# A change to a kernel

A Trainium2 kernel in raw Bass. Each change is traced through the code before it is run; then its result is given, and at the end why.

## The inputs

From the reference program:

~~~python
kernel_name = 'mk_seq_preln_d1_jaxref_r8_3dfc24'
~~~

The reference program's inputs, by name, type and shape:

~~~text
L0_attn_x: float32 [4, 1024, 256]
L0_attn_Wq: float32 [256, 256]
L0_attn_Wk: float32 [256, 256]
L0_attn_Wv: float32 [256, 256]
L0_attn_Wo: float32 [256, 256]
L0_attn_Wb: float32 [256, 16]
L0_ffn_gate_w: float32 [8, 256]
L0_ffn_w_gate: float32 [8, 256, 176]
L0_ffn_w_up: float32 [8, 256, 176]
L0_ffn_w_down: float32 [8, 176, 256]
L0_ffn_sw_gate: float32 [256, 704]
L0_ffn_sw_up: float32 [256, 704]
L0_ffn_sw_down: float32 [704, 256]
L0_ffn_shared_gate_w: float32 [256, 1]
~~~

## The kernel

This version passes the check below. Parts that the changes do not touch are left out, as marked.

~~~python
from contextlib import ExitStack
import concourse.bass as bass
import numpy as np
from concourse import mybir
from concourse.alu_op_type import AluOpType as ALU
F32 = mybir.dt.float32
BF16 = mybir.dt.bfloat16
F32R = mybir.dt.float32r
ACT = mybir.ActivationFunctionType
AX = mybir.AxisListType.X
P = 128
NB, N, D, H, HD = 4, 1024, 256, 16, 16
CT = 32
NC = N // CT
SUB = 16
NQ = N // P
NG = H // 4
E, I, IS = 8, 176, 704
# ... lines 19 to 21 left out
GP = 4
# ... lines 23 to 33 left out
def flat(ap):
    return ap.rearrange("p a b -> p (a b)")
def bc(ap, axis, n):
    shape = list(ap.shape)
    shape.insert(axis, n)
    return ap.unsqueeze(axis).broadcast_to(shape)
def hold(engine, semaphore, value, held):
    engine.wait_ge(semaphore, value)
    engine.sem_inc(held, 1)
def load_constants(nc, m):
# ... lines 44 to 51 left out
    with nc.Block() as block:
        @block.sync
        def _(sp):
            for k in range(4):
                for b in range(NB):
                    sp.dma_start(m.x[32 * b:32 * b + 32, 8 * k:8 * k + 8, :],
                                 m.x_in[b].rearrange("(c i) d -> i c d", i=CT)[:, 8 * k:8 * k + 8, :]) \
                        .then_inc(m.x_loaded[k], 16)
        @block.scalar
        def _(act):
            for dst, src in loads:
                act.dma_start(dst, src).then_inc(m.const_loaded, 16)
            act.wait_ge(m.ln_ready, NC + 2)
            nc.scalar.activation(m.rstd[:], m.rstd[:], ACT.Sqrt).then_inc(m.ln_sqrt, 1)
        @block.vector
        def _(dve):
# ... lines 68 to 83 left out
def projections(nc, m):
    bank = m.bank
    with nc.Block() as block:
        @block.vector
        def _(dve):
            with dve.Fori(0, NC // 2) as cc:
                for u in range(2):
# ... lines 91 to 99 left out
                    for w in range(2):
                        cos = bc(m.cosq[:, bass.ds(c, 1), :].rearrange("p a e -> p (a e)"), 1, 2 * H)
                        sin = bc(m.sinq[:, bass.ds(c, 1), :].rearrange("p a e -> p (a e)"), 1, 2 * H)
                        nc.vector.tensor_tensor(m.rc[:, u, :, w, :], qk[:, :, w, :], cos, ALU.mult).then_inc(m.p_rot, 1)
                        nc.vector.tensor_tensor(m.rs[:, u, :, w, :], qk[:, :, 1 - w, :], sin, ALU.mult).then_inc(m.p_rot, 1)
        @block.gpsimd
        def _(pool):
            with pool.Fori(0, NC // 2) as cc:
                for u in range(2):
                    c = cc * 2 + u
                    pool.wait_ge(m.p_rot, 4 * c + 9)
                    for i in range(2):
                        out = (m.q[:, bass.ds(c, 1), :] if i == 0 else m.kv[:, bass.ds(c, 1), 0, :]) \
                            .rearrange("p a (h w e) -> p (a h) w e", h=H, w=2)
                        hs = slice(H * i, H * i + H)
                        for w, op in ((0, ALU.subtract), (1, ALU.add)):
                            last = nc.gpsimd.tensor_tensor(
                                out[:, :, w, :], m.rc[:, u, hs, w, :], m.rs[:, u, hs, w, :], op)
                    last.then_inc(m.p_rope, 1)
        @block.tensor
        def _(pe):
            with pe.Fori(0, NC // 2) as cc:
                for u in range(2):
                    c = cc * 2 + u
                    pe.wait_ge(m.p_xn, c + 1)
                    pe.wait_ge(m.p_xte, c + 1)
# ... lines 126 to 128 left out
                    last.then_inc(m.p_xt, 1)
                    pe.wait_ge(m.p_xte, c + 2)
                    pe.wait_ge(m.p_rot, 4 * c + 1)
                    pe.wait_ge(m.p_v, c + 1)
# ... lines 133 to 140 left out
        def _(act):
            with act.Fori(0, NC // 2) as cc:
                for u in range(2):
                    c = cc * 2 + u
                    act.wait_ge(m.p_xt, c + 2)
                    nc.scalar.copy(flat(m.xnt[:, u, :, :]), bank(0)[:, 0:D]).then_inc(m.p_xte, 1)
                    act.wait_ge(m.p_qk, c + 1)
                    nc.scalar.copy(m.kv[:, bass.ds(c, 1), 1, :].rearrange("p a d -> p (a d)"), bank(4)[:, 0:D])
                    nc.scalar.copy(m.beta[:, bass.ds(c, 1), :].rearrange("p a h -> p (a h)"),
                                   bank(4)[:, D:D + H]).then_inc(m.p_v, 1)
def normalise_keys(nc, m):
    k_all = m.kv[:, :, 0, :].rearrange("p c (h e) -> p c h e", h=H)
    with nc.Block() as block:
        @block.vector
        def _(dve):
            nc.vector.tensor_scalar(m.q[:, :, :], m.q[:, :, :], HD ** -0.5, None, ALU.mult).then_inc(m.k_q, 1)
            sq = m.sq[:].rearrange("p c (h e) -> p c h e", h=H)
            for j in range(4):
                cs = slice(8 * j, 8 * j + 8)
                nc.vector.tensor_tensor(m.sq[:, cs, :], m.kv[:, cs, 0, :], m.kv[:, cs, 0, :],
                                        ALU.mult).then_inc(m.k_sq, 1)
            for j in range(4):
                cs = slice(8 * j, 8 * j + 8)
                dve.wait_ge(m.k_sq, j + 1)
                nc.vector.tensor_reduce(m.rn[:, cs, :], sq[:, cs], AX, ALU.add).then_inc(m.k_ss, 1)
            dve.wait_ge(m.k_ss, 4)
            nc.vector.tensor_scalar(m.rn[:], m.rn[:], 1e-6, None, ALU.add).then_inc(m.k_ss, 1)
# ... lines 168 to 170 left out
            nc.vector.tensor_scalar(m.beta[:], m.beta[:], 1.0, None, ALU.add).then_inc(m.k_beta, 1)
            dve.wait_ge(m.k_beta, 1)
            nc.vector.reciprocal(m.beta[:], m.beta[:]).then_inc(m.k_beta, 1)
            dve.wait_ge(m.k_beta, 2)
            nc.vector.tensor_scalar(m.beta[:], m.beta[:], 2.0, None, ALU.mult).then_inc(m.k_beta, 1)
            dve.wait_ge(m.k_ss, 6)
            for j in range(4):
                cs = slice(8 * j, 8 * j + 8)
                for c in range(8 * j, 8 * j + 8):
                    last = nc.vector.tensor_tensor(k_all[:, c], k_all[:, c], bc(m.rn[:, c, :], 2, HD), ALU.mult)
                last.then_inc(m.k_norm, 1)
            dve.wait_ge(m.k_beta, 3)
            for s in range(2):
                nc.vector.tensor_scalar(m.beta_half[:, s, :], m.beta[:].rearrange("p c h -> p (c h)"),
                                        m.rowmask[:, s:s + 1], None, ALU.mult).then_inc(m.k_beta, 1)
            nc.vector.transpose(m.beta_lane[:], m.beta[:].rearrange("p c h -> p (c h)")).then_inc(m.k_lane, 1)
            dve.wait_ge(m.k_lane, 1)
            nc.vector.tensor_scalar(m.beta_lane[:], m.beta_lane[:], -1.0, None, ALU.mult).then_inc(m.k_lane, 1)
        @block.scalar
        def _(act):
            act.wait_ge(m.k_ss, 5)
            nc.scalar.activation(m.rn[:], m.rn[:], ACT.Sqrt).then_inc(m.k_sqrt, 1)
            nc.scalar.activation(m.beta[:], m.beta[:], ACT.Exp, scale=-1.0).then_inc(m.k_sqrt, 1)
        @block.gpsimd
        def _(pool):
            pool.wait_ge(m.k_beta, 3)
            for j in range(4):
                pool.wait_ge(m.k_norm, j + 1)
                for c in range(8 * j, 8 * j + 8):
                    last = nc.gpsimd.tensor_tensor(
                        m.sq[:, c, :].rearrange("p (h e) -> p h e", h=H), k_all[:, c],
                        bc(m.beta[:, c, :], 2, HD), ALU.mult)
                last.then_inc(m.k_kb, 1)
        @block.sync
        def _(sp):
            sp.wait_ge(m.k_q, 1)
            sp.dma_start(m.q_dram, m.q[:]).then_inc(m.k_stored, 16)
            for j in range(4):
# ... lines 209 to 426 stand in the diff
                        dve.wait_ge(m.r_vo, 2 * c + s + 1)
                        split = "p (k j e) -> p k j e"
                        nc.vector.tensor_tensor(
# ... lines 430 to 446 stand in the diff
    for k in range(3):
        out = stack[:, :, :, term[k][0], :]
        source = x if k == 0 else rest
        if n:
            hold(pool, done, base + n, held)
        pool.tensor_copy(out, source).then_inc(done, 1)
        n += 1
        hold(pool, done, base + n, held)
        if k < 2:
            pool.tensor_tensor(rest, source, out, ALU.subtract).then_inc(done, 1)
            n += 1
        for t in term[k][1:]:
            pool.tensor_copy(stack[:, :, :, t, :], out).then_inc(done, 1)
# ... lines 460 to 472 left out
def attention(nc, m):
    bank, bank16 = m.bank, m.bank16
    def everywhere(engine, iteration):
        iteration(-1, NG - 2, False, True)
        iteration(-1, NG - 1, True, True)
        with engine.Fori(0, NB - 1) as seq:
            for g in range(NG):
                iteration(seq, g, True, True)
        for g in range(NG):
            iteration(NB - 1, g, g < NG - 1, g < NG - 2)
# ... lines 483 to 488 left out
    sums = flat(m.psum[:, 4:6, :])
    with nc.Block() as block:
        @block.sync
        def _(sp):
            def load(buffers, seq):
                for i in buffers:
                    dst, src = ((m.kn, m.kb_dram), (m.qn, m.q_dram), (m.vn2, m.v_dram))[i]
# ... lines 496 to 499 left out
            def iteration(seq, g, maxima, operands):
# ... lines 501 to 507 left out
                if g == 0:
                    sp.dma_start(m.xres[:], m.x_seq[:, bass.ds(seq * NQ, NQ), :]).then_inc(m.o_x, 16)
# ... lines 510 to 517 left out
                if g == NG - 1 and not (isinstance(seq, int) and seq < 0):
                    for t in range(NQ):
                        sp.wait_ge(m.o_x1, seq * NQ + t + 2)
# ... lines 521 to 529 left out
        def _(pool):
            def iteration(seq, g, maxima, operands):
                unit = seq * NG + g
                if maxima:
# ... lines 534 to 538 left out
                    nc.gpsimd.tensor_copy(
                        m.vg[:, (g + 1) % 2, :, :, 0:HD],
                        m.vn2[:, :, HD * h:HD * h + 64].rearrange("p t (j e) -> p t j e", j=4)).then_inc(m.v_vg, 1)
# ... lines 542 to 557 left out
        def _(pe):
            def iteration(seq, g, maxima, operands):
                unit = seq * NG + g
                now, after, later = 4 * g, 4 * ((g + 1) % NG), 4 * ((g + 2) % NG)
                first = isinstance(seq, int) and seq < 0
# ... lines 563 to 576 left out
                def values(kt, i):
                    piece, pair = divmod(i, 2)
# ... lines 579 to 616 left out
                def fill(n):
# ... lines 618 to 620 left out
                    done = (unit + 2) * NG
# ... lines 622 to 684 left out
        def _(act):
            def iteration(seq, g, maxima, operands):
                unit = seq * NG + g
                first = isinstance(seq, int) and seq < 0
# ... lines 689 to 708 left out
        def _(dve):
# ... lines 710 to 754 left out
            def iteration(seq, g, maxima, operands):
                unit = seq * NG + g
                if maxima:
                    maxima_of(unit + 1)
                if operands:
                    for n in range(NG, FILLS):
                        dve.wait_ge(m.a_t, (unit + 2) * FILLS + n + 1)
                        copy_operand(nc.vector.tensor_copy, m.ks, g, n).then_inc(m.a_ke, 1)
                if not isinstance(seq, int) or seq >= 0:
                    dve.wait_ge(m.v_o, unit * NQ + NQ + 2)
                    nc.vector.tensor_copy(m.ot[:, g, :], sums).then_inc(m.v_read, 1)
                    if g == NG - 1:
                        output(seq)
# ... lines 768 to 772 left out
def second_norm(nc, m):
    bank = m.bank
# ... lines 775 to 791 left out
    parts = [[w[:, i, k, :] for i in range(2)] for w in (m.wg, m.wu_ffn) for k in range(2)]
# ... lines 793 to 800 left out
    with nc.Block() as block:
        @block.sync
        def _(sp):
# ... lines 804 to 819 left out
        def _(act):
# ... lines 821 to 849 left out
        def _(dve):
# ... lines 851 to 883 left out
        def _(pe):
# ... lines 885 to 903 left out
def router(nc, m):
    NT = NB * NQ
    le, ex, gate = m.lg[:, :, 0:E], m.ex[:], m.lg[:, :, E]
    with nc.Block() as block:
        @block.vector
        def _(dve):
# ... lines 910 to 948 left out
        def _(act):
            act.wait_ge(m.t_dve, 2)
            nc.scalar.activation(ex, ex, ACT.Exp).then_inc(m.t_exp, 1)
            nc.scalar.activation(gate, gate, ACT.Exp, scale=-1.0).then_inc(m.t_exp, 1)
        @block.tensor
        def _(pe):
            pe.wait_ge(m.t_dve, 5 + 8 + 5 + 5 + 5)
            for t in range(NT):
                last = nc.tensor.transpose(m.bank16(t // 8)[0:3 * (E + 1), P * (t % 8):P * (t % 8) + P],
                                           m.cparts[:, t].rearrange("p r e -> p (r e)"), m.ident16[:])
                if t % 8 == 7:
                    last.then_inc(m.t_turn, 1)
def experts(nc, m):
    bank = m.bank
# ... lines 963 to 965 left out
    with nc.Block() as block:
        @block.sync
        def _(sp):
# ... lines 969 to 971 left out
            def group(s, u, more):
# ... lines 973 to 978 left out
                sp.dma_start(m.out_seq[:, bass.ds(s * 4, 4), :], m.xg[:, 0]).then_inc(m.e_st, 16)
# ... lines 980 to 988 left out
        def _(pool):
            def split(s, ss, u, first):
                hold(pool, m.e_xt[u], ss * 16 + 16, m.held_pool)
                if not first:
                    hold(pool, m.e_g, s * NI - NI, m.held_pool)
                nc.gpsimd.tensor_copy(m.xtp[:, u, 0], m.xt[:, u]).then_inc(m.e_parts, 1)
                hold(pool, m.e_parts, s * 2 + 1, m.held_pool)
                nc.gpsimd.tensor_tensor(m.xtp[:, u, 1], m.xt[:, u], m.xtp[:, u, 0].bitcast(F32), ALU.subtract) \
                    .then_inc(m.e_parts, 1)
            for u in range(2):
                split(u, 0, u, True)
            with pool.Fori(1, NTG // 2) as ss:
                for u in range(2):
                    split(ss * 2 + u, ss, u, False)
        @block.tensor
        def _(pe):
# ... lines 1005 to 1037 left out
        def _(act):
            with act.Fori(0, NTG) as s:
                for n in range(NI):
                    act.wait_ge(m.e_g, s * NI + n + 1)
                    act.wait_ge(m.e_h, before(s, n) + 1)
                    nc.scalar.activation(m.sg[:, n % 2, :], bank(3 * (n % 2))[:], ACT.Silu).then_inc(m.e_s, 1)
        @block.vector
        def _(dve):
            with dve.Fori(0, NTG) as s:
                for n in range(NI):
                    dve.wait_ge(m.e_s, s * NI + n + 1)
                    nc.vector.tensor_tensor(m.sg[:, n % 2, :], m.sg[:, n % 2, :], bank(3 * (n % 2) + 1)[:],
                                            ALU.mult).then_inc(m.e_t, 1)
                    dve.wait_ge(m.e_t, s * NI + n + 1)
                    nc.vector.tensor_tensor(m.hw[:, n % 2], m.sg[:, n % 2, :], bank(3 * (n % 2) + 2)[:],
                                            ALU.mult).then_inc(m.e_h, 1)
# ... lines 1054 to 1061 left out
                for i in range(2):
                    x = flat(m.xg[:, 0, 2 * i:2 * i + 2, :])
                    nc.vector.tensor_tensor(x, bank(6 + i)[:], x, ALU.add).then_inc(m.e_y, 1)
def layer(nc, ins, consts, out):
# ... lines 1066 to 1073 left out
        return nc.dram_tensor(name, shape, dt, kind="Internal").ap()
    m.q_dram = dram("q_dram", [P, NC, D])
    m.kb_dram = dram("kb_dram", [P, NC, D])
    m.v_dram = dram("v_dram", [P, NC, D])
    m.x1_dram = dram("x1_dram", [P, NB * NQ, D])
    m.xt_dram = dram("xt_dram", [P, NTG, 2, TG])
    m.max_dram = dram("max_dram", [12, N], BF16)
    with ExitStack() as whole:
        def sems(names):
            return [whole.enter_context(nc.semaphore(name)) for name in names.split()]
        m.const_loaded, m.const_done, m.ln_ready, m.ln_sqrt, m.ln_done, m.bn_done = sems("const_loaded const_done ln_ready ln_sqrt ln_done bn_done")
        m.p_xn, m.p_xt, m.p_xte, m.p_qk, m.p_rot, m.p_rope, m.p_v = sems("p_xn p_xt p_xte p_qk p_rot p_rope p_v")
# ... lines 1086 to 1092 stand in the diff
        m.a_ke, = sems("a_ke")
        m.m_max, m.m_s, m.m_part, m.m_t, m.m_rows, m.m_out, m.m_in = sems("m_max m_s m_part m_t m_rows m_out m_in")
        m.v_read, m.v_vg, m.v_exp, m.v_s, m.v_o = sems("v_read v_vg v_exp v_s v_o")
        m.o_x, m.o_x1, m.o_st, m.o_n, m.o_t, m.o_te, m.o_tt = sems("o_x o_x1 o_st o_n o_t o_te o_tt")
        m.o_mm, m.o_bn = sems("o_mm o_bn")
        m.f_gate, m.f_pad, m.f_const, m.f_xn, m.f_ln, m.f_sqrt = sems("f_gate f_pad f_const f_xn f_ln f_sqrt")
        m.f_t, m.f_lg, m.f_lge, m.f_te, m.f_high, m.f_low = sems("f_t f_lg f_lge f_te f_high f_low")
        m.t_dve, m.t_exp, m.t_turn, m.t_out = sems("t_dve t_exp t_turn t_out")
        m.e_st, m.e_x, m.e_y, m.e_h, m.e_g, m.e_d, m.e_t = sems("e_st e_x e_y e_h e_g e_d e_t")
# ... lines 1102 to 1110 stand in the diff
        m.f_x = sems("f_x0 f_x1")
        m.f_xs = sems("f_xs0 f_xs1")
        m.f_w = sems("f_w0 f_w1")
        m.e_xt = sems("e_xt0 e_xt1")
        m.psum = whole.enter_context(nc.psum_tensor("psum", [P, 8, 512], F32))[:]
        m.bank = lambda i: m.psum[:, i, :]
        m.bank16 = lambda i: m.psum[:, i, :].bitcast(BF16)
        def sb(stack, name, shape, dt=F32):
            return stack.enter_context(nc.sbuf_tensor(name, shape, dt))[:]
        m.ident = sb(whole, "ident", [P, P])
        m.ident16 = sb(whole, "ident16", [P, P], BF16)
        m.mv = sb(whole, "mv", [P, NC, 2])
# ... lines 1123 to 1125 left out
        with ExitStack() as first:
            m.q = sb(first, "q", [P, NC, D])
            m.kv = sb(first, "kv", [P, NC, 2, D])
            m.beta = sb(first, "beta", [P, NC, H])
            m.beta_half = sb(first, "beta_half", [P, 2, NC * H])
            m.beta_lane = sb(first, "beta_lane", [P, NC // 2, 2 * H])
            m.rowmask = sb(first, "rowmask", [P, 2])
            m.pairmask = sb(first, "pairmask", [P, 34])
            with ExitStack() as stack:
                m.x = sb(stack, "x", [P, NC, D])
                m.cosq = sb(stack, "cosq", [P, NC, 8])
                m.sinq = sb(stack, "sinq", [P, NC, 8])
                m.w_in = sb(stack, "w_in", [P, 2, 3 * D + H])
                m.stats = sb(stack, "stats", [P, NC, 6])
                m.xn = sb(stack, "xn", [P, 2, D])
                m.xnt = sb(stack, "xnt", [P, 2, 2, P])
                m.rc = sb(stack, "rc", [P, 2, 2 * H, 2, 8])
                m.rs = sb(stack, "rs", [P, 2, 2 * H, 2, 8])
                m.rn = sb(stack, "rn", [P, NC, H])
                m.sq = m.x
                load_constants(nc, m)
# ... lines 1147 to 1177 stand in the diff
            m.vn2 = sb(stack, "vn2", [P, NQ, D])
            m.rest = sb(stack, "rest", [P, NQ, 4, HD])
            m.stage_k = sb(stack, "stage_k", [P, 2, NQ, 4, TERMS, HD], BF16)
            m.stage_q = sb(stack, "stage_q", [P, 2, NQ, 4, TERMS, HD], BF16)
            m.ks = sb(stack, "ks", [P, H, N], BF16)
            m.qs = sb(stack, "qs", [P, H, N], BF16)
            m.wo = sb(stack, "wo", [P, 2, D])
            m.masks = sb(stack, "masks", [P, 2, P])
            m.mask_qk = sb(stack, "mask_qk", [P, P], BF16)
            m.mask_kq = sb(stack, "mask_kq", [P, P], BF16)
            m.nmax = sb(stack, "nmax", [P, 2, NQ, 4])
            m.mparts = sb(stack, "mparts", [P, NQ, 3, 4], BF16)
            m.mrows = sb(stack, "mrows", [12, N], BF16)
            m.rsum = sb(stack, "rsum", [P, 2, H])
# ... lines 1192 to 1198 left out
        with ExitStack() as stack:
# ... lines 1200 to 1203 left out
            m.ct = sb(stack, "ct", [3 * (E + 1), NB * N], BF16)
            m.xg = sb(stack, "xg", [P, 2, 4, D])
            with ExitStack() as inner:
# ... lines 1207 to 1228 left out
def constants():
# ... lines 1230 to 1233 left out
    pair = np.zeros((P, 34), np.float32)
# ... lines 1235 to 1270 left out
~~~

## The check

Each version is built for the chip and then run in the instruction-level simulator with its race detector on. The run must end, and the outputs must be finite and agree with the reference within bounds. A version can fail by a data race, a semaphore race, a deadlock, NaN or inf, wrong values, a read of memory that it has not written, or a refusal by the build. The simulator fills memory that was never written with NaN and refuses most reads of bytes that still belong to an earlier tile.

## Change 1, to the kernel above

~~~diff
--- before.py
+++ after.py
@@ -209,218 +209,250 @@
                 sp.wait_ge(m.k_kb, j + 1)
                 sp.dma_start(m.kb_dram[:, 8 * j:8 * j + 8, :], m.sq[:, 8 * j:8 * j + 8, :]).then_inc(m.k_stored, 16)
             sp.wait_ge(m.k_stored, 16 * 5)
-def triangular_inverses(nc, m):
+PT = 2 * GP
+ROW_STEPS = 4
+WHOLE_ROWS = 8
+SLOTS = GP + WHOLE_ROWS + 2 * (SUB - 1 - WHOLE_ROWS) + 2
+def delta_rule(nc, m):
     bank = m.bank
-    solve_steps = 2 + 4 * (SUB - 1)
+    def everywhere(engine, iteration, prelude):
+        iteration(-2, False, False, True)
+        iteration(-1, False, True, True)
+        prelude()
+        with engine.Fori(0, NC // PT - 2) as p:
+            iteration(p, True, True, True)
+        iteration(NC // PT - 2, True, True, False)
+        iteration(NC // PT - 1, True, False, False)
+    def nothing():
+        pass
     with nc.Block() as block:
         @block.gpsimd
         def _(pool):
-            with pool.Fori(0, NC // 2 // GP) as gg:
-                for i in range(2 * GP):
-                    c = gg * (2 * GP) + i
-                    hold(pool, m.g_kt, c + 1, m.held_pool)
-                    nc.gpsimd.tensor_copy(m.kc[:], m.kv[:, bass.ds(c, 1), 0, :].rearrange("p a d -> p (a d)")) \
-                        .then_inc(m.g_kc, 1)
-                hold(pool, m.x_back, gg * GP + GP + 1, m.held_pool)
-                nc.gpsimd.tensor_copy(m.xt[:, bass.ds(gg * GP, GP), :], m.xb[:]).then_inc(m.x_copy, 1)
+            def keys(c):
+                hold(pool, m.g_kt, c + 1, m.held_pool)
+                nc.gpsimd.tensor_copy(m.kc[:], m.kv[:, bass.ds(c, 1), 0, :].rearrange("p a d -> p (a d)")) \
+                    .then_inc(m.g_kc, 1)
+            def steps(p, i, recur, gram, more):
+                c = p * PT + i
+                if recur:
+                    for s in range(2):
+                        pool.wait_ge(m.r_ds, 2 * c + s + 1)
+                        nc.gpsimd.tensor_tensor(
+                            m.kb[:, s].rearrange("p (h e) -> p h e", h=H),
+                            m.kv[:, bass.ds(c, 1), 0, :].rearrange("p a (h e) -> p (a h) e", h=H),
+                            bc(m.beta_half[:, s, bass.ds(c * H, H)], 2, HD), ALU.mult).then_inc(m.r_kb, 1)
+                if gram:
+                    keys(c + 2 * PT)
+                if recur:
+                    if more:
+                        pool.wait_ge(m.r_wu_mm, c + 1)
+                        fetch(p, i + 2)
+                    for s in range(2):
+                        hold(pool, m.r_vn, 2 * c + s + 1, m.held_pool)
+                        if s == 0:
+                            hold(pool, m.r_v, c + 1, m.held_pool)
+                        nc.gpsimd.tensor_tensor(m.vt[:, s], m.vn[:, s], m.rowmask[:, s:s + 1].broadcast_to([P, D]),
+                                                ALU.mult).then_inc(m.r_vo, 1)
+                    hold(pool, m.r_vo, 2 * c + 4, m.held_pool)
+                    nc.gpsimd.tensor_tensor(m.v[:, bass.ds(c, 1), :].rearrange("p a d -> p (a d)"), m.vt[:, 0],
+                                            m.vt[:, 1], ALU.add).then_inc(m.r_v, 1)
+            def fetch(p, i):
+                c, u, g = p * PT + i, i % 2, i % PT // 2
+                if g == 0:
+                    hold(pool, m.x_back, p * GP + (i // PT) * GP + GP, m.held_pool)
+                x_t = m.xb[:, g].rearrange("p (i u h) -> p u h i", i=32, u=2)
+                nc.gpsimd.tensor_copy(m.xc[:, u], x_t[:, u]).then_inc(m.r_xc, 1)
+                nc.gpsimd.tensor_copy(m.kvc[:, u], m.kv[:, bass.ds(c, 1), :, :].rearrange("p a w d -> p (a w) d")) \
+                    .then_inc(m.r_xc, 1)
+            def iteration(p, recur, solve, gram):
+                for i in range(PT):
+                    steps(p, i, recur, gram, solve or i < PT - 2)
+            def prelude():
+                fetch(0, 0)
+                fetch(0, 1)
+            everywhere(pool, iteration, prelude)
         @block.tensor
         def _(pe):
-            with pe.Fori(0, NC) as c:
+            def turn_keys(c):
                 pe.wait_ge(m.g_kc, c + 1)
                 pe.wait_ge(m.g_kt1, c + 1)
                 for k in range(2):
-                    last = nc.tensor.transpose(bank(0)[:, k * P:(k + 1) * P], m.kc[:, k * P:(k + 1) * P], m.ident[:])
+                    last = nc.tensor.transpose(bank(4)[:, (2 + k) * P:(3 + k) * P], m.kc[:, k * P:(k + 1) * P],
+                                               m.ident[:])
                 last.then_inc(m.g_kt, 1)
+            def gram_matrices(c):
                 pe.wait_ge(m.g_kt2, 2 * c + 2)
                 hold(pe, m.g_out, 2 * c + 1, m.held)
                 for k in range(2):
                     for b in range(NB):
                         for j in range(4):
                             r = slice(32 * j, 32 * j + 32)
-                            out = bank(4 + j)[32 * b:32 * b + 32, 64 * k:64 * k + 64].rearrange("p (s t) -> p s t", s=2)
+                            f = slice(P + 64 * k, P + 64 * k + 64)
+                            out = bank(4 + j)[32 * b:32 * b + 32, f].rearrange("p (s t) -> p s t", s=2)
                             last = nc.tensor.matmul(out, m.kt1[r, k, 32 * b:32 * b + 32],
                                                     m.kt2[r, :, k, 32 * b:32 * b + 32], start=True, stop=True)
                 last.then_inc(m.g_mm, 1)
+            def heads_wu(u, hs):
+                for h in hs:
+                    for b in range(NB):
+                        r = slice(32 * b, 32 * b + 32)
+                        last = nc.tensor.matmul(bank(b)[r, 32 * h:32 * h + 32].rearrange("p (w e) -> p w e", w=2),
+                                                m.xc[r, u, h, :], m.kvc[r, u, :, HD * h:HD * h + HD],
+                                                start=True, stop=True)
+                return last
+            def transpose_w(c, u):
+                pe.wait_ge(m.r_wu, 4 * c + 4)
+                for k in range(2):
+                    last = nc.tensor.transpose(bank(0)[:, k * P:(k + 1) * P], m.wu[:, u, 0, k * P:(k + 1) * P],
+                                               m.ident[:])
+                last.then_inc(m.r_wt_mm, 1)
+            def steps(p, i, gram, more):
+                c, u = p * PT + i, i % 2
+                pe.wait_ge(m.r_wt, c + 1)
+                parts = [range(0, 6), range(6, 11), range(11, 16)]
+                for s in range(2):
+                    hold(pe, m.r_s, 2 * c + s + 1, m.held)
+                    for b in range(NB):
+                        for k in range(2):
+                            for j in range(4):
+                                r = slice(32 * j, 32 * j + 32)
+                                last = nc.tensor.matmul(bank(4 + j)[32 * b:32 * b + 32, 32 * k:32 * k + 32],
+                                                        m.wt[r, u, k, 32 * b:32 * b + 32], m.s[r, b, k, :],
+                                                        start=True, stop=True)
+                    last.then_inc(m.r_ws, 1)
+                    if more:
+                        if s == 0:
+                            hold(pe, m.r_xc, 2 * c + 4, m.held)
+                        last = heads_wu(1 - u, parts[2 * s])
+                        if s == 1:
+                            last.then_inc(m.r_wu_mm, 1)
+                    pe.wait_ge(m.r_vn, 2 * c + s + 1)
+                    hold(pe, m.r_kb, 2 * c + s + 1, m.held)
+                    for k in range(2):
+                        for j in range(4):
+                            for b in range(NB):
+                                r = slice(32 * b, 32 * b + 32)
+                                f = slice(k * P + 32 * j, k * P + 32 * j + 32)
+                                last = nc.tensor.matmul(bank(4 + b)[32 * j:32 * j + 32, 64 + 32 * k:96 + 32 * k],
+                                                        m.kb[r, s, f], m.vn[r, s, f], start=True, stop=True)
+                    last.then_inc(m.r_ds, 1)
+                    if s == 0 and gram:
+                        turn_keys(c + 2 * PT)
+                    if s == 0 and more:
+                        heads_wu(1 - u, parts[1])
+                if more:
+                    transpose_w(c + 1, 1 - u)
+                if gram:
+                    gram_matrices(c + 2 * PT)
+            def iteration(p, recur, solve, gram):
+                for i in range(PT):
+                    if recur:
+                        steps(p, i, gram, solve or i < PT - 1)
+                    else:
+                        turn_keys(p * PT + i + 2 * PT)
+                        gram_matrices(p * PT + i + 2 * PT)
+            def prelude():
+                pe.wait_ge(m.r_xc, 2)
+                heads_wu(0, range(H)).then_inc(m.r_wu_mm, 1)
+                transpose_w(0, 0)
+            everywhere(pe, iteration, prelude)
         @block.scalar
         def _(act):
-            with act.Fori(0, NC // 2) as g:
-                for u in range(2):
-                    c = g * 2 + u
-                    act.wait_ge(m.g_kt, c + 2)
-                    act.wait_ge(m.g_mm, c + 1)
-                    nc.scalar.copy(flat(m.kt1[:]), bank(0)[:, 0:D]).then_inc(m.g_kt1, 1)
-                    act.wait_ge(m.g_kt1, c + 2)
-                    for s in range(2):
-                        nc.scalar.activation(flat(m.kt2[:, s, :, :]), flat(m.kt1[:]), ACT.Copy,
-                                             scale=m.pairmask[:, 32 + s:33 + s]).then_inc(m.g_kt2, 1)
-                    act.wait_ge(m.g_mm, c + 2)
-                    if u == 0:
-                        act.wait_ge(m.g_tr, g + 1)
-                    for k in range(2):
-                        src = m.psum[:, 4:8, 64 * k:64 * k + 64].rearrange("p j (s t) -> p j s t", s=2)
-                        dst = m.gs[:].rearrange("p (t u k j s) -> p u k j s t", t=32, u=2, k=2, j=4)[:, u, k]
-                        nc.scalar.copy(dst, src).then_inc(m.g_out, 1)
-        @block.vector
-        def _(dve):
-            xl = m.xl[:].rearrange("p g (i k) -> p g i k", i=32)
-            gram = m.gram[:].rearrange("p (j i) -> p i j", j=32)
-            with dve.Fori(0, NC // 2 // GP) as gg:
-                n = 0
-                base = gg * solve_steps
-                dve.wait_ge(m.x_back, gg * GP + 1)
-                nc.vector.memset(m.xl[:], 0.0).then_inc(m.solve, 1)
-                n += 1
-                dve.wait_ge(m.solve, base + n)
-                nc.vector.memset(m.xl[:, :, 0:1024:33], 1.0).then_inc(m.solve, 1)
-                n += 1
-                for g in range(GP):
-                    dve.wait_ge(m.g_out, gg * (4 * GP) + g * 4 + 5)
-                    dve.wait_ge(m.g_an, gg * (2 * GP) + 2 * g + 1)
-                    nc.vector.transpose(m.gram[:], m.gs[:]).then_inc(m.g_tr, 1)
-                    dve.wait_ge(m.g_tr, gg * GP + g + 2)
-                    beta = m.beta_lane[:, bass.ds(gg * GP + g, 1), :].rearrange("p a j -> p (a j)")
-                    for s in range(2):
-                        r = slice(SUB * s, SUB * s + SUB)
-                        nc.vector.tensor_tensor(m.an[:, s, g], gram[:, r, r], bc(beta[:, r], 1, SUB),
-                                                ALU.mult).then_inc(m.g_an, 1)
-                dve.wait_ge(m.g_an, gg * (2 * GP) + 2 * GP + 1)
-                for i in range(1, SUB):
-                    for s in range(2):
-                        dve.wait_ge(m.solve, base + n - s)
-                        r = slice(SUB * s, SUB * s + i)
-                        nc.vector.tensor_tensor(m.prod[:, s, :, 0:i, 0:i], bc(m.an[:, s, :, i, 0:i], 2, i),
-                                                xl[:, :, r, r].rearrange("p g j k -> p g k j"),
-                                                ALU.mult).then_inc(m.solve, 1)
-                        n += 1
-                    for s in range(2):
-                        dve.wait_ge(m.solve, base + n - 1)
-                        nc.vector.tensor_reduce(xl[:, :, SUB * s + i, SUB * s:SUB * s + i],
-                                                m.prod[:, s, :, 0:i, 0:i], AX, ALU.add).then_inc(m.solve, 1)
-                        n += 1
-                assert n == solve_steps
-                dve.wait_ge(m.solve, base + n)
-                dve.wait_ge(m.x_copy, gg + 1)
-                for g in range(GP):
-                    nc.vector.transpose(m.xb[:, g, :], m.xl[:, g, :]).then_inc(m.x_back, 1)
-def recurrence(nc, m):
-    bank = m.bank
-    def heads_wu(pe, u, hs):
-        for h in hs:
-            for b in range(NB):
-                r = slice(32 * b, 32 * b + 32)
-                last = nc.tensor.matmul(bank(b)[r, 32 * h:32 * h + 32].rearrange("p (w e) -> p w e", w=2),
-                                        m.xc[r, u, h, :], m.kvc[r, u, :, HD * h:HD * h + HD],
-                                        start=True, stop=True)
-        return last
-    def transpose_w(pe, c, u):
-        pe.wait_ge(m.r_wu, 4 * c + 4)
-        for k in range(2):
-            last = nc.tensor.transpose(bank(0)[:, k * P:(k + 1) * P], m.wu[:, u, 0, k * P:(k + 1) * P], m.ident[:])
-        last.then_inc(m.r_wt_mm, 1)
-    def steps(pe, c, u, more):
-        pe.wait_ge(m.r_wt, c + 1)
-        if more:
-            pe.wait_ge(m.r_xc, 2 * c + 4)
-        parts = [range(0, 6), range(6, 11), range(11, 16)]
-        for s in range(2):
-            hold(pe, m.r_s, 2 * c + s + 1, m.held)
-            for b in range(NB):
+            def keys(c):
+                act.wait_ge(m.g_kt, c + 2)
+                act.wait_ge(m.g_mm, c + 1)
+                nc.scalar.copy(flat(m.kt1[:]), bank(4)[:, 2 * P:4 * P]).then_inc(m.g_kt1, 1)
+                act.wait_ge(m.g_kt1, c + 2)
+                for s in range(2):
+                    nc.scalar.activation(flat(m.kt2[:, s, :, :]), flat(m.kt1[:]), ACT.Copy,
+                                         scale=m.pairmask[:, 32 + s:33 + s]).then_inc(m.g_kt2, 1)
+            def gram_out(i):
                 for k in range(2):
-                    for j in range(4):
-                        r = slice(32 * j, 32 * j + 32)
-                        last = nc.tensor.matmul(bank(4 + j)[32 * b:32 * b + 32, 32 * k:32 * k + 32],
-                                                m.wt[r, u, k, 32 * b:32 * b + 32], m.s[r, b, k, :],
-                                                start=True, stop=True)
-            last.then_inc(m.r_ws, 1)
-            if more:
-                last = heads_wu(pe, 1 - u, parts[2 * s])
-                if s == 1:
-                    last.then_inc(m.r_wu_mm, 1)
-            pe.wait_ge(m.r_vn, 2 * c + s + 1)
-            hold(pe, m.r_kb, 2 * c + s + 1, m.held)
-            for k in range(2):
-                for j in range(4):
-                    for b in range(NB):
-                        r = slice(32 * b, 32 * b + 32)
-                        f = slice(k * P + 32 * j, k * P + 32 * j + 32)
-                        last = nc.tensor.matmul(bank(4 + b)[32 * j:32 * j + 32, 64 + 32 * k:96 + 32 * k],
-                                                m.kb[r, s, f], m.vn[r, s, f], start=True, stop=True)
-            last.then_inc(m.r_ds, 1)
-            if more and s == 0:
-                heads_wu(pe, 1 - u, parts[1])
-        if more:
-            transpose_w(pe, c + 1, 1 - u)
-    with nc.Block() as block:
-        @block.gpsimd
-        def _(pool):
-            def fetch(g, u):
-                x_t = m.xt[:, bass.ds(g, 1), :].rearrange("p a (i u h) -> p a u h i", i=32, u=2)
-                nc.gpsimd.tensor_copy(m.xc[:, u], x_t[:, 0, u]).then_inc(m.r_xc, 1)
-            def body(g, u, more):
-                c = g * 2 + u
-                for s in range(2):
-                    pool.wait_ge(m.r_ds, 2 * c + s + 1)
-                    nc.gpsimd.tensor_tensor(
-                        m.kb[:, s].rearrange("p (h e) -> p h e", h=H),
-                        m.kv[:, bass.ds(c, 1), 0, :].rearrange("p a (h e) -> p (a h) e", h=H),
-                        bc(m.beta_half[:, s, bass.ds(c * H, H)], 2, HD), ALU.mult).then_inc(m.r_kb, 1)
-                if more:
-                    pool.wait_ge(m.r_wu_mm, c + 1)
-                    fetch(g + 1, u)
-                    nc.gpsimd.tensor_copy(m.kvc[:, u], m.kv[:, bass.ds(c + 2, 1), :, :].rearrange("p a w d -> p (a w) d")) \
-                        .then_inc(m.r_xc, 1)
-                for s in range(2):
-                    hold(pool, m.r_vn, 2 * c + s + 1, m.held_pool)
-                    if s == 0:
-                        hold(pool, m.r_v, c + 1, m.held_pool)
-                    nc.gpsimd.tensor_tensor(m.vt[:, s], m.vn[:, s], m.rowmask[:, s:s + 1].broadcast_to([P, D]),
-                                            ALU.mult).then_inc(m.r_vo, 1)
-                hold(pool, m.r_vo, 2 * c + 4, m.held_pool)
-                nc.gpsimd.tensor_tensor(m.v[:, bass.ds(c, 1), :].rearrange("p a d -> p (a d)"), m.vt[:, 0], m.vt[:, 1],
-                                        ALU.add).then_inc(m.r_v, 1)
-            for u in range(2):
-                fetch(0, u)
-                nc.gpsimd.tensor_copy(m.kvc[:, u], m.kv[:, u]).then_inc(m.r_xc, 1)
-            with pool.Fori(0, NC // 2 - 1) as g:
-                for u in range(2):
-                    body(g, u, True)
-            for u in range(2):
-                body(NC // 2 - 1, u, False)
-        @block.tensor
-        def _(pe):
-            pe.wait_ge(m.r_xc, 2)
-            heads_wu(pe, 0, range(H)).then_inc(m.r_wu_mm, 1)
-            transpose_w(pe, 0, 0)
-            with pe.Fori(0, NC // 2 - 1) as g:
-                for u in range(2):
-                    steps(pe, g * 2 + u, u, True)
-            for u in range(2):
-                steps(pe, NC - 2 + u, u, u == 0)
-        @block.scalar
-        def _(act):
-            def body(c, u, first=False):
+                    src = m.psum[:, 4:8, P + 64 * k:P + 64 * k + 64].rearrange("p j (s t) -> p j s t", s=2)
+                    dst = m.gs[:, i // 2].rearrange("p (t u k j s) -> p u k j s t", t=32, u=2, k=2, j=4)[:, i % 2, k]
+                    nc.scalar.copy(dst, src).then_inc(m.g_out, 1)
+            def w_and_u(c, u):
                 act.wait_ge(m.r_wu_mm, c + 1)
-                if not first:
-                    act.wait_ge(m.r_vn, 2 * c - 2)
                 for b in range(NB):
                     r = slice(32 * b, 32 * b + 32)
                     nc.scalar.copy(m.wu[r, u].rearrange("p w (h e) -> p w h e", h=H),
                                    bank(b)[r, :].rearrange("p (h w e) -> p w h e", h=H, w=2)).then_inc(m.r_wu, 1)
                 act.wait_ge(m.r_wt_mm, c + 1)
-                if not first:
-                    act.wait_ge(m.r_ws, 2 * c - 2)
                 nc.scalar.copy(flat(m.wt[:, u]), bank(0)[:, 0:D]).then_inc(m.r_wt, 1)
-            body(0, 0, True)
-            body(1, 1)
-            with act.Fori(1, NC // 2) as g:
-                for u in range(2):
-                    body(g * 2 + u, u)
+            def iteration(p, recur, solve, gram):
+                for i in range(PT):
+                    c = p * PT + i
+                    if gram:
+                        keys(c + 2 * PT)
+                    if recur and (solve or i < PT - 1):
+                        w_and_u(c + 1, 1 - i % 2)
+                    if gram:
+                        act.wait_ge(m.g_mm, c + 2 * PT + 2)
+                        if i % 2 == 0 and not (isinstance(p, int) and p == -2):
+                            act.wait_ge(m.g_tr, (p + 1) * GP + i // 2 + 1)
+                        gram_out(i)
+            def prelude():
+                w_and_u(0, 0)
+            everywhere(act, iteration, prelude)
         @block.vector
         def _(dve):
-            nc.vector.memset(m.s[:], 0.0).then_inc(m.r_s, 1)
-            with dve.Fori(0, NC // 2) as g:
-                for u in range(2):
-                    c = g * 2 + u
+            xl = m.xl[:].rearrange("p g (i k) -> p g i k", i=32)
+            gram_t = m.gram[:].rearrange("p (j i) -> p i j", j=32)
+            def systems(p, g):
+                pair = p * GP + g
+                dve.wait_ge(m.g_out, 4 * pair + 5)
+                dve.wait_ge(m.g_an, 2 * pair + 1)
+                nc.vector.transpose(m.gram[:], m.gs[:, g]).then_inc(m.g_tr, 1)
+                dve.wait_ge(m.g_tr, pair + 1)
+                beta = m.beta_lane[:, bass.ds(pair, 1), :].rearrange("p a j -> p (a j)")
+                for s in range(2):
+                    r = slice(SUB * s, SUB * s + SUB)
+                    nc.vector.tensor_tensor(m.an[:, s, g], gram_t[:, r, r], bc(beta[:, r], 1, SUB),
+                                            ALU.mult).then_inc(m.g_an, 1)
+            def products(p, i):
+                done = p * (ROW_STEPS * (SUB - 1)) + ROW_STEPS * (i - 1)
+                if i == 1:
+                    dve.wait_ge(m.g_an, (p + 1) * (2 * GP) + 1)
+                for s in range(2):
+                    if i > 1:
+                        dve.wait_ge(m.solve, done - 1 + s)
+                    r = slice(SUB * s, SUB * s + i)
+                    nc.vector.tensor_tensor(m.prod[:, s, :, 0:i, 0:i], bc(m.an[:, s, :, i, 0:i], 2, i),
+                                            xl[:, :, r, r].rearrange("p g j k -> p g k j"),
+                                            ALU.mult).then_inc(m.solve, 1)
+            def sums(p, i):
+                done = p * (ROW_STEPS * (SUB - 1)) + ROW_STEPS * (i - 1)
+                for s in range(2):
+                    dve.wait_ge(m.solve, done + 1 + s)
+                    nc.vector.tensor_reduce(xl[:, :, SUB * s + i, SUB * s:SUB * s + i],
+                                            m.prod[:, s, :, 0:i, 0:i], AX, ALU.add).then_inc(m.solve, 1)
+            def back(p, half):
+                if half == 0:
+                    dve.wait_ge(m.solve, (p + 1) * (ROW_STEPS * (SUB - 1)))
+                    if not isinstance(p, int) or p > 0:
+                        dve.wait_ge(m.r_xc, p * (2 * PT))
+                for g in range(half * GP // 2, (half + 1) * GP // 2):
+                    nc.vector.transpose(m.xb[:, g, :], m.xl[:, g, :]).then_inc(m.x_back, 1)
+                if half == 1:
+                    dve.wait_ge(m.x_back, (p + 1) * GP)
+            def solve_slot(p, n):
+                if n < GP:
+                    systems(p, n)
+                elif n < GP + WHOLE_ROWS:
+                    products(p, n - GP + 1)
+                    sums(p, n - GP + 1)
+                elif n < SLOTS - 2:
+                    i, part = divmod(n - GP - WHOLE_ROWS, 2)
+                    (products, sums)[part](p, WHOLE_ROWS + 1 + i)
+                elif n < SLOTS:
+                    back(p, n - (SLOTS - 2))
+            def iteration(p, recur, solve, gram):
+                if not recur:
+                    for n in range(SLOTS if solve else 0):
+                        solve_slot(p + 1, n)
+                    return
+                for i in range(PT):
+                    c, u = p * PT + i, i % 2
                     dve.wait_ge(m.r_wu, 4 * c + 4)
                     for s in range(2):
                         dve.wait_ge(m.r_ws, 2 * c + s + 1)
@@ -430,17 +462,28 @@
                             m.vn[:, s].rearrange(split, k=2, j=4), m.wu[:, u, 1].rearrange(split, k=2, j=4),
                             m.psum[:, 4:8, 0:64].rearrange("p j (k e) -> p k j e", k=2),
                             ALU.subtract).then_inc(m.r_vn, 1)
+                        if solve:
+                            solve_slot(p + 1, 4 * i + 2 * s)
                         dve.wait_ge(m.r_ds, 2 * c + s + 3)
                         nc.vector.tensor_tensor(
                             m.ds[:], m.psum[:, 4:8, 64:128].rearrange("p b (k e) -> p b k e", k=2),
                             bc(bc(m.pairmask[:, 0:32], 1, 2), 1, NB), ALU.mult).then_inc(m.r_dsm, 1)
                         dve.wait_ge(m.r_dsm, 2 * c + s + 1)
                         nc.vector.tensor_tensor(m.s[:], m.s[:], m.ds[:], ALU.add).then_inc(m.r_s, 1)
+                        if solve:
+                            solve_slot(p + 1, 4 * i + 2 * s + 1)
+            nc.vector.memset(m.xl[:], 0.0).then_inc(m.x_clear, 1)
+            dve.wait_ge(m.x_clear, 1)
+            nc.vector.memset(m.xl[:, :, 0:1024:33], 1.0).then_inc(m.x_clear, 1)
+            nc.vector.memset(m.s[:], 0.0).then_inc(m.r_s, 1)
+            dve.wait_ge(m.x_clear, 2)
+            everywhere(dve, iteration, nothing)
         @block.sync
         def _(sp):
-            sp.wait_ge(m.r_v, NC + 1)
-            sp.dma_start(m.v_dram, m.v[:]).then_inc(m.r_stored, 16)
-            sp.wait_ge(m.r_stored, 16)
+            for p in range(NC // PT):
+                sp.wait_ge(m.r_v, PT * (p + 1) + 1)
+                sp.dma_start(m.v_dram[:, PT * p:PT * p + PT, :], m.v[:, PT * p:PT * p + PT, :]).then_inc(m.r_stored, 16)
+            sp.wait_ge(m.r_stored, 16 * (NC // PT))
 def split_and_stack(pool, held, stack, x, rest, parts, done, base):
     term = [[t for t in range(TERMS) if parts[t] == k] for k in range(3)]
     n = 0
@@ -1086,7 +1129,7 @@
         m.k_q, m.k_sq, m.k_ss, m.k_sqrt, m.k_beta, m.k_lane, m.k_norm = sems("k_q k_sq k_ss k_sqrt k_beta k_lane k_norm")
         m.k_kb, m.k_stored = sems("k_kb k_stored")
         m.g_kc, m.g_kt, m.g_kt1, m.g_kt2, m.g_mm, m.g_out, m.g_tr = sems("g_kc g_kt g_kt1 g_kt2 g_mm g_out g_tr")
-        m.solve, m.x_back, m.x_copy, m.g_an, m.held, m.held_sp, m.held_pool = sems("solve x_back x_copy g_an held held_sp held_pool")
+        m.solve, m.x_back, m.x_clear, m.g_an, m.held, m.held_sp, m.held_pool = sems("solve x_back x_clear g_an held held_sp held_pool")
         m.r_xc, m.r_wu_mm, m.r_wu, m.r_wt_mm, m.r_wt, m.r_kb, m.r_ws = sems("r_xc r_wu_mm r_wu r_wt_mm r_wt r_kb r_ws")
         m.r_vn, m.r_ds, m.r_dsm, m.r_s, m.r_vo, m.r_v, m.r_stored = sems("r_vn r_ds r_dsm r_s r_vo r_v r_stored")
         m.a_const, m.a_masks, m.a_vg, m.a_k, m.a_q, m.a_t, m.a_qe = sems("a_const a_masks a_vg a_k a_q a_t a_qe")
@@ -1102,9 +1145,8 @@
         m.e_s, m.e_parts, m.e_high, m.e_low = sems("e_s e_parts e_high e_low")
         m.starts = [
             (m.e_d, 1), (m.e_h, 1), (m.e_st, 1), (m.e_y, 1), (m.g_an, 1), (m.g_kt, 1), (m.g_kt1, 1), (m.g_mm, 1), (m.g_out, 1),
-            (m.g_tr, 1), (m.o_x1, 1), (m.p_rope, 2), (m.p_rot, 5), (m.p_v, 1), (m.p_xt, 1), (m.p_xte, 1),
-            (m.r_ds, 2), (m.r_v, 1), (m.r_vo, 2), (m.v_exp, 2), (m.v_o, 2), (m.v_read, 1), (m.x_back, 1),
-            (m.x_copy, 1),
+            (m.o_x1, 1), (m.p_rope, 2), (m.p_rot, 5), (m.p_v, 1), (m.p_xt, 1), (m.p_xte, 1),
+            (m.r_ds, 2), (m.r_v, 1), (m.r_vo, 2), (m.v_exp, 2), (m.v_o, 2), (m.v_read, 1),
         ]
         m.x_loaded = sems("x_loaded0 x_loaded1 x_loaded2 x_loaded3")
         m.a_loaded = sems("a_loaded0 a_loaded1 a_loaded2")
@@ -1147,31 +1189,26 @@
                 projections(nc, m)
                 normalise_keys(nc, m)
             with ExitStack() as stack:
-                m.xt = sb(stack, "xt", [P, NC // 2, 1024])
-                with ExitStack() as inner:
-                    m.an = sb(inner, "an", [P, 2, GP, SUB, SUB])
-                    m.prod = sb(inner, "prod", [P, 2, GP, SUB - 1, SUB - 1])
-                    m.gs = sb(inner, "gs", [P, 1024])
-                    m.gram = sb(inner, "gram", [P, 1024])
-                    m.kc = sb(inner, "kc", [P, D])
-                    m.kt1 = sb(inner, "kt1", [P, 2, P])
-                    m.kt2 = sb(inner, "kt2", [P, 2, 2, P])
-                    scratch = m.q.rearrange("p c d -> p (c d)")
-                    m.xl, m.xb = (scratch[:, i * GP * 1024:(i + 1) * GP * 1024].rearrange("p (g f) -> p g f", g=GP)
-                                  for i in range(2))
-                    triangular_inverses(nc, m)
-                with ExitStack() as inner:
-                    m.xc = sb(inner, "xc", [P, 2, H, CT])
-                    m.kvc = sb(inner, "kvc", [P, 2, 2, D])
-                    m.wu = sb(inner, "wu", [P, 2, 2, D])
-                    m.wt = sb(inner, "wt", [P, 2, 2, P])
-                    m.kb = sb(inner, "kb", [P, 2, D])
-                    m.vn = sb(inner, "vn", [P, 2, D])
-                    m.vt = sb(inner, "vt", [P, 2, D])
-                    m.s = sb(inner, "s", [P, NB, 2, 32])
-                    m.ds = sb(inner, "ds", [P, NB, 2, 32])
-                    m.v = m.q
-                    recurrence(nc, m)
+                m.xl = sb(stack, "xl", [P, GP, 1024])
+                m.xb = sb(stack, "xb", [P, GP, 1024])
+                m.an = sb(stack, "an", [P, 2, GP, SUB, SUB])
+                m.prod = sb(stack, "prod", [P, 2, GP, SUB - 1, SUB - 1])
+                m.gs = sb(stack, "gs", [P, GP, 1024])
+                m.gram = sb(stack, "gram", [P, 1024])
+                m.kc = sb(stack, "kc", [P, D])
+                m.kt1 = sb(stack, "kt1", [P, 2, P])
+                m.kt2 = sb(stack, "kt2", [P, 2, 2, P])
+                m.xc = sb(stack, "xc", [P, 2, H, CT])
+                m.kvc = sb(stack, "kvc", [P, 2, 2, D])
+                m.wu = sb(stack, "wu", [P, 2, 2, D])
+                m.wt = sb(stack, "wt", [P, 2, 2, P])
+                m.kb = sb(stack, "kb", [P, 2, D])
+                m.vn = sb(stack, "vn", [P, 2, D])
+                m.vt = sb(stack, "vt", [P, 2, D])
+                m.s = sb(stack, "s", [P, NB, 2, 32])
+                m.ds = sb(stack, "ds", [P, NB, 2, 32])
+                m.v = m.q
+                delta_rule(nc, m)
         with ExitStack() as stack:
             m.kn = sb(stack, "kn", [P, NQ, D])
             m.qn = sb(stack, "qn", [P, NQ, D])
~~~

### Trace

1. Hunks in order.
 - `triangular_inverses` and `recurrence` merge into `delta_rule`, run by `everywhere(engine, iteration, prelude)` over periods -2, -1, 0 to 3.
 - Pool: `keys`, `fetch` from `m.xb`, and `kb`/`vt`/`v` interleave. `m.xt` and `x_copy` go.
 - PE: key transposes move from bank 0 to `bank(4)[:, (2 + k) * P:(3 + k) * P]`, columns 256-511. Gram outputs move to columns 128-255 of banks 4-7. `heads_wu` stays in banks 0-3, and the ws/ds matmuls stay in columns 0-63 and 64-127 of banks 4-7.
 - ACT: `keys`, `w_and_u`, `gram_out`. The old waits on `r_vn` and `r_ws` disappear.
 - DVE: the solve is cut into slots inside the recurrence, and `xl` is cleared once under `x_clear`.
 - SP: `v` is stored in four parts.
 - Semaphores: `x_clear` replaces `x_copy`. Starts of `g_tr` and `x_back` become 0.
 - SBUF: `xl`, `xb` become tensors of their own, `gs` grows to `[P, GP, 1024]`, and everything is live together.

2. Space. Before, the larger phase held 65536 + 27680 = 93216 bytes per partition. After: 16384 + 16384 + 8192 + 7200 + 16384 + 4096 + 1024 + 1024 + 2048 + 22528 = 95264. Growth is 2048 bytes. The printed outer tensors add about 107664, giving 202928 against roughly 212992 usable. Lines 1123 to 1125 are left out, so the total is not exact.

3. Slot counts. PT = 8 and NC // PT = 4. SLOTS = 4 + 8 + 14 + 2 = 28, and a period offers 8 × 4 = 32 slots. Slots 4-11 do rows 1-8, slots 12-25 do rows 9-15 in halves, and slots 26-27 do `back`. Every row is covered once.

4. Solve counters. Each row makes 4 increments (two products, two sums), 60 per period. For row 2, `done` = 60p + 4: product s = 0 waits 60p + 3 (sum 0 of row 1) and s = 1 waits 60p + 4. `sums` waits `done + 1 + s`. All increments come from DVE. Could a stale `xl` leak between periods? Row i reads only rows and columns below i. Lower entries are rewritten row by row and upper ones keep the initial zeros, while `dve.wait_ge(m.x_back, (p + 1) * GP)` ends the reads first.

5. `gs` and `gram`. `systems` for pair 0 waits `g_out` >= 5, that is 1 + 4 from chunks 0 and 1. ACT in period -1 writes chunk 8 into `gs[:, 0]` after `g_tr` >= 1, which pair 0's transpose gives. In period 1, chunk 24 waits `g_tr` >= 9, which is pair 8. This fits the new start of 0.

6. `xb` and `fetch`. `back(1)` waits `r_xc` >= 16, eight fetches of two. `fetch(p, 8)` waits `x_back` 4p + 8. Is there a cycle at i = 6, where Pool waits for slots 26 and 27? Pool has already issued both `kb` and `keys(c + 16)`, and chunk c+1's fetch was made at i = 5. PE and DVE can therefore finish chunk 6, and slot 27 frees Pool. No deadlock here.

7. ACT's removed waits. `w_and_u(c)` overwrites `wu[u]` of chunk c-2. It waits `r_wu_mm` >= c + 1, set by PE at s = 1 of steps(c-1), after PE passed `r_vn` >= 2(c-1) + 1. That covers both vn of chunk c-2. The `wt[u]` reads are earlier PE matmuls, which complete in order. Covered transitively.

8. Recurrence counters. `r_s` starts at 0 and the memset makes 1; PE holds at 2c + s + 1. `r_ds` starts at 2 and DVE waits 2c + s + 3. `v` overwrites `m.q`, whose store ended under `sp.wait_ge(m.k_stored, 16 * 5)`. The SP store waits `r_v` >= 9 for the first eight chunks. These agree.

9. PSUM banks 4-7, prologue. The old key transposes had bank 0 while ACT read Gram results out of banks 4-7. Now both use bank 4. Period -2, chunk 0: PE ends `gram_matrices(0)` with `g_mm` = 2, and ACT starts `gram_out`, reading `m.psum[:, 4:8, P + 64 * k:...]`. PE goes on to `turn_keys(1)`, which waits `g_kc` >= 2 and `g_kt1` >= 2. `g_kt1` became 2 before Gram 0, and Pool's `keys(1)` needs only `g_kt` >= 2. Does any wait make PE hold for `g_out`? The only such hold, `hold(pe, m.g_out, 2 * c + 1, m.held)`, sits in `gram_matrices(1)`, after those transposes. PE thus writes bank 4, columns 256-511, on all partitions, with nothing ordering it against ACT's read of bank 4, columns 128-255.

10. Do disjoint columns save it? No bytes overlap. The Trainium skill's PSUM page states that TensorE writing and ScalarE or VectorE reading the same bank and 32-partition quadrant at once is a collision even at disjoint columns, so guarding goes by bank. The check counts a PSUM bank conflict among its races.

11. The same test in the steady state, chunk c, s = 0. After the ds matmuls `last.then_inc(m.r_ds, 1)`, DVE reads `m.psum[:, 4:8, 64:128]`. PE runs `turn_keys(c + 2 * PT)` into bank 4, waiting only on `g_kc` and `g_kt1`, neither of which follows DVE's read. This is a second unordered pair.

12. Two more pairs. ACT's copy of `bank(4)[:, 2 * P:4 * P]` is not ordered with PE's s = 1 ws matmuls, which hold only on `r_s`. At the chunk's end, ACT raises `r_wt` in `w_and_u(c + 1)` before `gram_out`, so the next `steps` can write columns 0-63 of banks 4-7 during ACT's Gram read, and DVE can read there too.

13. Banks 0-3 stay clean: `transpose_w` waits `r_wu` 4c + 4 and the next `heads_wu` follows `r_wt`. The old code kept banks 4-7 to one engine at a time by its waits.

14. Weighing. Counters, buffers and cycles close, and the arithmetic should be right. The one fault found is bank sharing without order, first between `turn_keys(1)` and `gram_out` of chunk 0, missing on every schedule. The forecast is a PSUM bank conflict reported as a data race. The doubt is whether the detector works by bank or by bytes; by bytes the version would pass.

Verdict before the run: it fails with a data race (chance of passing: 42 in 100).

### Result

The version failed with a data race.

~~~text
PsumBankConflict: PSUM bank conflict (core 0): Activation READ(psum) and the earlier PE WRITE(psum) both use PSUM bank 4, partitions 0-31, and nothing orders them: the earlier instruction is PE instruction #228 and engine Activation is only synchronized with PE instructions through #226.
Prior Instruction I-1556 :  PE Matmult out=[dt.float32@psum_set+2432:[[4096, 128], [1, 128]]] in=[dt.float32@ident_set:[[128, 128], [1, 128]], dt.float32@kc_set+128:[[256, 128], [1, 128]]] start_tensor_calc=True stop_tensor_calc=True is_transpose=True tile_size=(128, 128) tile_position=(0, 0)  update:S[g_kt]++1
Current Instruction I-7637 : ACT TensorCopy wait:S[g_mm]>=2 out=[dt.float32@gs_set:[[4096, 128], [1, 8], [32, 32]]] in=[dt.float32@psum_set+2176:[[4096, 128], [512, 4], [1, 64]]]  update:S[g_out]++1
~~~

## Trying a fix

Step 9 found it. Offset 2432 is bank 4, column 384, the second transpose of `turn_keys(1)`; 2176 is column 128, `gram_out` of chunk 0 behind `g_mm` >= 2. Steps 11 and 12 name sibling pairs. PE must wait for each read of banks 4-7.

~~~diff
--- before.py
+++ after.py
@@ -293,4 +293,5 @@
                                                     m.kt2[r, :, k, 32 * b:32 * b + 32], start=True, stop=True)
                 last.then_inc(m.g_mm, 1)
+                hold(pe, m.g_out, 2 * c + 3, m.held)
             def heads_wu(u, hs):
                 for h in hs:
@@ -312,4 +313,6 @@
                 parts = [range(0, 6), range(6, 11), range(11, 16)]
                 for s in range(2):
+                    if s == 1 and gram:
+                        pe.wait_ge(m.g_kt1, c + 2 * PT + 2)
                     hold(pe, m.r_s, 2 * c + s + 1, m.held)
                     for b in range(NB):
@@ -338,4 +341,5 @@
                     last.then_inc(m.r_ds, 1)
                     if s == 0 and gram:
+                        pe.wait_ge(m.r_dsm, 2 * c + 1)
                         turn_keys(c + 2 * PT)
                     if s == 0 and more:
@@ -344,4 +348,5 @@
                     transpose_w(c + 1, 1 - u)
                 if gram:
+                    pe.wait_ge(m.r_dsm, 2 * c + 2)
                     gram_matrices(c + 2 * PT)
             def iteration(p, recur, solve, gram):
~~~

`g_out` reaches 2c + 3 after both Gram copies, `g_kt1` reaches c + 2 after the key copy, and `r_dsm` reaches 2c + s + 1 after DVE's read. PE therefore writes banks 4-7 only after each reader. ACT's Gram copy needs `g_tr` from a slot DVE reaches earlier, so no cycle appears. Space is unchanged. The risk is a fault hidden behind this one, such as a removed ACT wait or a Pool ordering gap. Chance of passing: 85 in 100.

The patched version passed the check.

The run passed, so the reported conflict is gone and no hidden fault shows; a chip was not tried. The patch cures the fault, but the run tested its four waits together, so none is proven alone. It gives up overlap: PE holds key transposes and Gram matmuls until DVE has read the ds output. After period -1 the new `g_out` hold also delays `heads_wu` in banks 0-3. The old hold in `gram_matrices` is now redundant.

## Why change 1 failed

The deciding rule, in the message and in the Trainium skill's "PSUM — Partial Sum Buffer", goes by bank and 32-partition quadrant, disjoint columns included. Before the change, `bank(0)` took the key transposes and banks 4-7 the Gram outputs, so the lack of a `g_out` wait in front of the transposes did no harm. A chip would be harmed when the two overlap: the page gives an error and mostly wrong reads.

The trace in hindsight. The forecast was right. Steps 9 and 10 decided it, and both hold. The doubt in step 14, whether the detector works "by bank or by bytes", is settled: by bank, since the columns are disjoint, and the message names the quadrant, partitions 0-31. The further pairs of steps 11 and 12 were not run alone; the patched version orders them as well, with its waits on `r_dsm`, `g_kt1` and `g_out`. Step 2 left its total open for the left-out lines 1123 to 1125; the build got past it.

To carry over. When a change moves matmul or transpose outputs into a PSUM bank that another engine reads, check that a wait orders each write against that engine's reads of the same bank and 32-partition quadrant, even where the columns differ.
